# A change to a kernel

A Trainium2 kernel in raw Bass. Each change is traced through the code before it is run; then its result is given, and at the end why.

## The inputs

From the reference program:

~~~python
kernel_name = 'mk_decoder_preln_d2_seqx_r4_bdb4b0'
~~~

The reference program's inputs, by name, type and shape:

~~~text
x: float32 [32, 128, 256]
ctx_1024: float32 [32, 128, 256]
L0_attn_Wq: float32 [256, 256]
L0_attn_bq: float32 [256]
L0_attn_Wk: float32 [256, 256]
L0_attn_bk: float32 [256]
L0_attn_Wv: float32 [256, 256]
L0_attn_bv: float32 [256]
L0_xattn_W_Q: float32 [16, 256, 16]
L0_xattn_W_K: float32 [16, 256, 16]
L0_xattn_W_V: float32 [16, 256, 16]
L0_xattn_g_w: float32 [256, 256]
L0_xattn_g_b: float32 [256]
L0_xattn_out_w: float32 [256, 256]
L0_xattn_out_b: float32 [256]
L0_ffn_Wg: float32 [256, 8]
L0_ffn_W1: float32 [8, 256, 512]
L0_ffn_W2: float32 [8, 256, 512]
L0_ffn_W3: float32 [8, 512, 256]
L1_attn_omega_proj_w: float32 [2016, 256]
L1_attn_omega_proj_b: float32 [2016]
L1_attn_omega_out_w: float32 [256, 64]
L1_attn_omega_out_b: float32 [256]
L1_attn_vq_proj_in_w: float32 [64, 256]
L1_attn_vq_proj_in_b: float32 [64]
L1_attn_vq_proj_out_w: float32 [256, 64]
L1_attn_vq_proj_out_b: float32 [256]
L1_attn_codebook: float32 [64, 64]
L1_attn_omega_mix: float32 []
L1_attn_vq_mix: float32 []
L1_attn_norm_w: float32 [256]
L1_xattn_Wq: float32 [256, 256]
L1_xattn_bq: float32 [256]
L1_xattn_Wk: float32 [256, 16]
L1_xattn_bk: float32 [16]
L1_xattn_Wv: float32 [256, 16]
L1_xattn_bv: float32 [16]
L1_ffn_routing_W: float32 [8, 256]
L1_ffn_expert_bias: float32 [8]
L1_ffn_sW1: float32 [256, 128]
L1_ffn_sb1: float32 [128]
L1_ffn_sW2: float32 [128, 256]
L1_ffn_sb2: float32 [256]
L1_ffn_rW1: float32 [8, 256, 128]
L1_ffn_rb1: float32 [8, 128]
L1_ffn_rW2: float32 [8, 128, 256]
L1_ffn_rb2: float32 [8, 256]
~~~

## The kernel

This version passes the check below. Parts that the changes do not touch are left out, as marked.

~~~python
import concourse.bass as bass
from concourse import mybir
from contextlib import ExitStack
f32 = mybir.dt.float32
f16 = mybir.dt.float16
bf16 = mybir.dt.bfloat16
i32 = mybir.dt.int32
u32 = mybir.dt.uint32
ALU = mybir.AluOpType
ACT = mybir.ActivationFunctionType
AX = mybir.AxisListType.X
B, S, D = 32, 128, 256
P = 128
DC = D // P
GB = 4
GT = GB * S
NG = B // GB
LN_EPS = 1e-5
E = 8
ONES = 32
TERMS = ((0, 0), (0, 1), (1, 0))
NH, HD = 16, 16
# ... lines 23 to 26 left out
    def sb(self, name, shape, dt=f32):
        return self.scope.enter_context(self.nc.sbuf_tensor(self.prefix + name, shape, dt))
    def ps(self, name, shape, dt=f32):
        return self.scope.enter_context(self.nc.psum_tensor(self.prefix + name, shape, dt))
# ... lines 31 to 38 left out
def spread(ap, n):
    return ap.unsqueeze(2).broadcast_to((ap.shape[0], ap.shape[1], n))
def repeat(ap, n):
    return ap.unsqueeze(1).broadcast_to((ap.shape[0], n, ap.shape[1]))
# ... lines 43 to 45 left out
        self.apart, self.apart2, self.both, self.dev, self.devs, self.mean, self.ve = (
            c.sb("rs_" + n, [P, GB]) for n in "apart apart2 both dev devs mean ve".split())
# ... lines 48 to 69 left out
    def __init__(self, c, X, ident, power, turn, used, kept=None):
        self.X, self.ident, self.power, self.turn, self.used = X, ident, power, turn, used
# ... lines 72 to 76 left out
        self.xh = c.sb("xh", [P, DC, GT], f16)
        self.xl = c.sb("xl", [P, DC, GT], f16)
        self.rstd_done = c.sem("ln_rstd_done")
        self.xn_done = c.sem("ln_xn_done")
        self.turned = c.sem("ln_turned")
        self.xh_done = c.sem("xh_done")
        self.xl_done = c.sem("xl_done")
# ... lines 84 to 97 left out
    def transpose(self, pe, g):
        pe.wait_ge(self.xn_done, g * GB + GB)
        for dc in range(DC):
            for b in range(GB):
                last = pe.transpose(self.turn[:, dc, b * S:(b + 1) * S], self.row(g, b)[:, dc * P:(dc + 1) * P],
                                    self.ident[:, :])
        last.then_inc(self.turned, 1)
    def high(self, act, g, first=False):
        act.wait_ge(self.turned, g + 1)
        if not first:
            sem, per = self.used
            act.wait_ge(sem, g * per)
        act.activation(self.xh[:, :, :], self.turn[:, :, :], ACT.Copy).then_inc(self.xh_done, 1)
    def low(self, dve, g):
        dve.wait_ge(self.xh_done, g + 1)
        dve.tensor_tensor(self.xl[:, :, :], self.turn[:, :, :], self.xh[:, :, :], ALU.subtract)\
           .then_inc(self.xl_done, 1)
# ... lines 115 to 129 left out
        self.loaded = {n: c.sem("ahead_" + n) for n in self.sources}
    def held(self, name):
        at, views = 0, []
# ... lines 133 to 142 left out
        self.loaded, self.views, self.factor = ahead.loaded[name], ahead.held(name), factor
        self.parts = [(flat(hi[:]), flat(lo[:])) for hi, lo in parts]
        self.count = len(parts)
        self.high_done, self.low_done = c.sem("weights_high_done"), c.sem("weights_low_done")
    def high(self, act, which=None):
        act.wait_ge(self.loaded, 16 * self.count)
        for n in which or range(self.count):
            act.activation(self.parts[n][0], self.views[n], ACT.Copy, scale=self.factor).then_inc(self.high_done, 1)
    def low(self, dve, which=None):
        for n in which or range(self.count):
            dve.wait_ge(self.high_done, n + 1)
            dve.scalar_tensor_tensor(self.parts[n][1], self.views[n], self.factor, self.parts[n][0],
                                     ALU.mult, ALU.subtract).then_inc(self.low_done, 1)
class SplitLoaded:
    WIDE, RING = 2048, 2
# ... lines 158 to 165 left out
        self.loaded = [c.sem(f"loaded{i}") for i in range(self.RING)]
        self.high_done, self.low_done = c.sem("high_done"), c.sem("low_done")
    def stage(self, n):
        at = n % self.RING * self.WIDE
# ... lines 170 to 175 left out
    def high(self, act):
        for n, (src, hi, lo, factor) in enumerate(self.pieces):
            act.wait_ge(self.loaded[n % self.RING], 16 * (n // self.RING + 1))
            act.activation(hi, self.stage(n), ACT.Copy, scale=factor).then_inc(self.high_done, 1)
    def low(self, dve):
        for n, (src, hi, lo, factor) in enumerate(self.pieces):
            dve.wait_ge(self.high_done, n + 1)
            dve.scalar_tensor_tensor(lo, self.stage(n), factor, hi, ALU.mult, ALU.subtract).then_inc(self.low_done, 1)
def project_features(pe, out, weight, cols, moving, done=None):
    steps = [(dc, a, b) for dc in range(DC) for a, b in TERMS]
    for n, (dc, a, b) in enumerate(steps):
        last = pe.matmul(out, weight[a][:, dc, cols], moving[b][:, dc, :], start=(n == 0), stop=(n == len(steps) - 1))
    return last
def project_tokens(pe, out, weight, cols, still, tokens):
    steps = [(dc, a, b) for dc in range(DC) for a, b in TERMS]
    for n, (dc, a, b) in enumerate(steps):
        last = pe.matmul(out, still[a][:, dc, tokens], weight[b][:, dc, cols], start=(n == 0),
                         stop=(n == len(steps) - 1))
    return last
def softmax_attention(nc, sems, X, ident, power, A, ahead):
    SCALE = 16.0
    HALVES_SCALE = 256.0
    FEATURES = DC * GB
    with ExitStack() as scope:
        c = Core(nc, scope, sems, "a_")
        W = {n: [c.sb(f"w{n}{t}", [P, DC, D], f16) for t in range(2)] for n in "qkv"}
        split = SplitHeld(c, ahead, "softmax_attention", [W[n] for n in "qkv"], SCALE)
# ... lines 203 to 206 left out
        xh, xl = ([c.sb(f"{n}{i}", [P, DC, GT], f16) for i in range(2)] for n in ("xh", "xl"))
# ... lines 208 to 244 left out
        R, later, later_in = A["retention_W"], dict(zip(RETENTION, ahead.held("retention"))), ahead.loaded["retention"]
# ... lines 246 to 248 left out
        with nc.Block() as block:
# ... lines 250 to 469 left out
            def _(act):
# ... lines 471 to 482 left out
                def exp_k(g):
# ... lines 484 to 486 left out
                    for n in range(FEATURES):
                        act.activation(samples(ex["k"])[:, n, :], samples(pC)[:, n, :], ACT.Exp, bias=nb["k"][:, n:n + 1],
                                       scale=1.0 / SCALE).then_inc(s["kexp"], 1)
# ... lines 490 to 508 left out
                def piece_upper(w):
                    def work(n):
                        act.wait_ge(piece_in[w][n % 2], 16 * (n // 2 + 1))
                        if n >= 2:
                            act.wait_ge(piece_out[w][n % 2], 32 * (n // 2))
                        act.activation(ph[w][n % 2][:, :], pf[w][n % 2][:, :], ACT.Copy, scale=HALVES_SCALE)\
                           .then_inc(piece_high[w], 1)
                    return work
# ... lines 517 to 532 left out
                act.activation(bq16[ONES:ONES + 1, :], bq[ONES:ONES + 1, :], ACT.Copy, scale=SCALE).then_inc(s["bias_high"], 1)
# ... lines 534 to 560 left out
def starts(value, n):
    return isinstance(value, int) and value == n
def own_steps(dve, s):
    count = [0]
    def wait(n):
        count[0] += n
# ... lines 567 to 575 stand in the diff
    SCALE = 256.0
    HID = HIDDEN
    HC = HID // P
    with ExitStack() as scope:
        c = Core(nc, scope, sems, "m_")
        owner = c.sb("owner", [P, TILES], i32)
        fetch, deliver = c.sb("fetch", [P, BLOCKS], u32), c.sb("deliver", [P, BLOCKS], u32)
        W1, W2 = ([c.sb(f"w{n}{t}", [P, E, DC, HID], f16) for t in range(2)] for n in (1, 2))
        W3 = [c.sb(f"w3{t}", [P, E, HC, D], f16) for t in range(2)]
        weights = [(A["split_w"][i, t], flat(w[t][:])) for i, w in enumerate((W1, W2, W3)) for t in range(2)]
        with ExitStack() as routing:
            dispatch(nc, Core(nc, routing, sems, "mr_"), X, ident, power, A, ahead, SCALE, weights, owner, fetch,
                     deliver)
        with ExitStack() as tiles:
            expert_tiles(nc, Core(nc, tiles, sems, "mt_"), ahead.area, ident, W1, W2, W3, SCALE, HC, owner, fetch,
                         deliver, A["token_rows"], A["expert_results"], flat(A["L1_attn_Wp"]), A["omega_parts"])
def dispatch(nc, r, X, ident, power, A, ahead, SCALE, weights, owner, fetch, deliver):
    ROWS_RING = 3
    PAIR = 2 * GB
# ... lines 595 to 597 left out
    lower = r.sb("lower", [P, E * E])
    before, ones = r.sb("before", [P, P], f16), r.sb("ones", [P, P], f16)
    tile_start = r.sb("tile_start", [P, TILES])
# ... lines 601 to 603 left out
    apart, apart2, both, dev, devs, mean, ve, rstd, shift = (
        r.sb(n, [P, B]) for n in "apart apart2 both dev devs mean ve rstd shift".split())
    rows = [r.sb(f"rows{i}", [P, GB, D]) for i in range(ROWS_RING)]
    xh, xl = ([r.sb(f"{n}{i}", [P, DC, GT], f16) for i in range(2)] for n in ("xh", "xl"))
    low, val, first, masked, second, picked = (
        r.sb(n, [P, B, E]) for n in "low val first masked second picked".split())
    at = masked
    chosen16 = r.sb("chosen16", [P, B, E], f16)
    top, best, top2, best2, ex, tot = (r.sb(n, [P, B]) for n in "top best top2 best2 ex tot".split())
# ... lines 613 to 619 stand in the diff
    held = [r.sb(f"held{i}", [P, PER, 2, BLOCKS], f16) for i in range(2)]
    second_choice, kept, token, unused, target = (
        r.sb(n, [P, BLOCKS]) for n in "second_choice kept token unused target".split())
    turn = [r.ps(f"turn{i}", [P, DC, GT]) for i in range(2)]
    logits = r.ps("logits", [P, 512])[:, 0:B * E].rearrange("p (b e) -> p b e", e=E)
    counts = r.ps("counts", [P, 512])[:, 0:(B + 1) * E].rearrange("p (b e) -> p b e", e=E)
    inverse = r.ps("inverse", [P, 512])[:, 0:2 * BLOCKS].rearrange("p (a n) -> p a n", a=2)
# ... lines 627 to 633 left out
    with nc.Block() as block:
        @block.sync
        def _(sp):
            for t, n in ((tile_start, "tile_start"), (lanes, "lanes"), (turns, "turns"), (behind, "behind_expert")):
# ... lines 638 to 644 left out
        def _(pe):
            def transpose(g):
                pe.wait_ge(s["xn"], GB * (g + 1))
                if g >= 2:
                    pe.wait_ge(s["xl"], g - 1)
                for dc in range(DC):
                    for b in range(GB):
                        last = pe.transpose(turn[g % 2][:, dc, b * S:(b + 1) * S],
                                            rows[g % ROWS_RING][:, b, dc * P:(dc + 1) * P], ident[:, :])
                last.then_inc(s["turned"], 1)
# ... lines 655 to 668 left out
            pe.matmul(counts[:, 0:B, :], before[:, :], chosen16[:, :, :], start=True, stop=False,
                      skip_group_check=True)
# ... lines 671 to 683 left out
        def _(act):
            def norm(g):
# ... lines 686 to 689 left out
                for b in range(g * GB, g * GB + GB):
                    act.activation(rows[g % ROWS_RING][:, b % GB, :], X[:, b, :], ACT.Identity,
                                   scale=rstd[:, b:b + 1], bias=shift[:, b:b + 1]).then_inc(s["xn"], 1)
            def high(g):
                act.wait_ge(s["turned"], g + 1)
                if g >= 2:
                    act.wait_ge(s["logits_done"], g - 1)
                act.activation(xh[g % 2][:, :, :], turn[g % 2][:, :, :], ACT.Copy).then_inc(s["xh"], 1)
# ... lines 698 to 742 left out
        def _(dve):
            wait = own_steps(dve, s["step"])
            def step(instruction):
                instruction.then_inc(s["step"], 1)
                wait(1)
# ... lines 748 to 801 left out
            dve.tensor_reduce(top2[:, :], masked[:, :, :], AX, ALU.max).then_inc(s["top2_ready"], 1)
            dve.wait_ge(s["top2_ready"], 1)
            earliest(val, best2, second, masked, spread(top2[:, :], E))
            dve.tensor_tensor(chosen16[:, :, :], first[:, :, :], second[:, :, :], ALU.add).then_inc(s["chosen_ready"], 1)
            dve.wait_ge(s["exp"], 1)
            step(dve.tensor_scalar(tot[:, :], ex[:, :], 1.0, None, ALU.add))
            step(dve.reciprocal(part[:, 0, :], tot[:, :]))
            step(dve.tensor_tensor(part[:, 1, :], part[:, 0, :], ex[:, :], ALU.mult))
# ... lines 810 to 822 stand in the diff
            ROUND = 1.5 * 2.0 ** 23
            step(dve.tensor_scalar(block_f[:, :, :], slot_f[:, :, :], 1.0 / P, 0.5 / P - 0.5, ALU.mult, ALU.add))
            step(dve.tensor_scalar(block_f[:, :, :], block_f[:, :, :], ROUND, ROUND, ALU.add, ALU.subtract))
            step(dve.tensor_copy(block16[:, :], block_f[:, :, :].rearrange("p k b -> p (k b)")))
            step(dve.scalar_tensor_tensor(lane16[:, :], block_f[:, :, :].rearrange("p k b -> p (k b)"), -float(P),
                                          slot_f[:, :, :].rearrange("p k b -> p (k b)"), ALU.mult, ALU.add))
            for n in range(CHUNKS):
                mine = slice(n * PER, (n + 1) * PER)
                if n >= 2:
                    dve.wait_ge(s["inverted"], n - 1)
                dve.tensor_tensor(in_block[n % 2][:, :, :], repeat(lanes[:, 0:BLOCKS], PER),
                                  spread(block16[:, mine], BLOCKS), ALU.is_equal).then_inc(s["in_block"], 1)
                dve.tensor_tensor(in_lane[n % 2][:, :, :], repeat(lanes[:, :], PER),
                                  spread(lane16[:, mine], P), ALU.is_equal).then_inc(s["in_lane"], 1)
# ... lines 837 to 844 stand in the diff
            step(dve.tensor_scalar(second_choice[:, :], inverse[:, 1, :], 64.0, None, ALU.is_ge))
            step(dve.scalar_tensor_tensor(kept[:, :], second_choice[:, :], -64.0, inverse[:, 1, :], ALU.mult, ALU.add))
            step(dve.scalar_tensor_tensor(token[:, :], inverse[:, 0, :], float(B), kept[:, :], ALU.mult, ALU.add))
            step(dve.tensor_scalar(fetch[:, :], token[:, :], -1.0, 0.0, ALU.add, ALU.max))
            step(dve.scalar_tensor_tensor(unused[:, :], token[:, :], 0.0, spare[:, :], ALU.is_equal, ALU.mult))
            step(dve.scalar_tensor_tensor(target[:, :], second_choice[:, :], float(B * S), token[:, :], ALU.mult, ALU.add))
            step(dve.scalar_tensor_tensor(deliver[:, :], target[:, :], -1.0, unused[:, :], ALU.add, ALU.add))
def expert_tiles(nc, c, area, ident, W1, W2, W3, SCALE, HC, owner, fetch, deliver, rows,
                 results, omega, omega_parts):
    HALF = HC // 2
    BLK = TILE // P
    INPUTS = 4
    turn = c.ps("turn", [P, DC, TILE])
    pU, pV = ([c.ps(f"{n}{i}", [P, HALF, TILE]) for i in range(2)] for n in ("pU", "pV"))
    pY = c.ps("pY", [P, BLK, D])
    xin = [c.sb(f"xin{i}", [P, BLK, D]) for i in range(INPUTS)]
    yout = [c.sb(f"yout{i}", [P, BLK, D]) for i in range(2)]
    xh, xl = ([c.sb(f"{n}{i}", [P, DC, TILE], f16) for i in range(2)] for n in ("xh", "xl"))
    sg, t_, h = ([area[:, (2 * n + i) * HALF * TILE:(2 * n + i + 1) * HALF * TILE].rearrange(
        "p (a t) -> p a t", a=HALF) for i in range(2)] for n in range(3))
# ... lines 865 to 879 stand in the diff
    with nc.Block() as block:
        @block.sync
        def _(sp):
            for n in range(len(pieces) + PIECES_IN_FLIGHT):
                if n >= PIECES_IN_FLIGHT:
                    m = n - PIECES_IN_FLIGHT
                    sp.wait_ge(piece_low, m + 1)
                    for t, half in enumerate((ph, pl)):
# ... lines 888 to 895 left out
        def _(pool):
# ... lines 897 to 911 stand in the diff
                gather(n)
            for n in range(TILES):
# ... lines 914 to 929 stand in the diff
            def up(n, p, half, e, first):
                pe.wait_ge(xl_done, n + 1)
                if not first:
                    pe.wait_ge(h_done, 2 * n - 1 + half)
                for ps, W, sem in ((pU, W1, u_done), (pV, W2, v_done)):
                    steps = [(dc, x, y) for dc in range(DC) for x, y in TERMS]
                    for j in range(HALF):
                        cols = slice((half * HALF + j) * P, (half * HALF + j + 1) * P)
# ... lines 938 to 941 left out
            def down(n, half, e, first):
                pe.wait_ge(hl_done, 2 * n + half + 1)
                if half == 0 and not first:
                    pe.wait_ge(y_copied, n)
                for j in range(HALF):
                    for a in range(BLK):
                        for m, (x, y) in enumerate(TERMS):
                            last = pe.matmul(pY[:, a, :], (hh, hl)[x][half][:, j, a * P:(a + 1) * P],
                                             W3[y][:, e, half * HALF + j, :],
# ... lines 951 to 976 stand in the diff
                    act.wait_ge(t_done, 2 * n - 1 + half)
                act.activation(sg[half][:, :, :], pU[half][:, :, :], ACT.Sigmoid, scale=1.0 / SCALE).then_inc(sg_done, 1)
            def hidden_high(n, half, first):
                act.wait_ge(h_done, 2 * n + half + 1)
                if not first:
                    act.wait_ge(down_done, 2 * n - 1 + half)
                act.activation(hh[half][:, :, :], h[half][:, :, :], ACT.Copy).then_inc(hh_done, 1)
            def result(n, k, p, old):
                act.wait_ge(down_done, 2 * n + 2)
# ... lines 986 to 991 stand in the diff
                if n >= PIECES_IN_FLIGHT:
                    act.wait_ge(piece_out[i], 32 * (n // PIECES_IN_FLIGHT))
                act.activation(ph[i][:, :], pf[i][:, :], ACT.Copy, scale=OMEGA_SCALE).then_inc(piece_high, 1)
            def step(n, k, p, age):
                sigmoid(n, 0, age == 0)
# ... lines 997 to 1018 stand in the diff
                    dve.wait_ge(hl_done, 2 * n - 1 + half)
                dve.tensor_tensor(t_[half][:, :, :], pU[half][:, :, :], sg[half][:, :, :], ALU.mult).then_inc(t_done, 1)
                dve.wait_ge(t_done, 2 * n + half + 1)
                dve.wait_ge(v_done, 2 * n + half + 1)
                dve.scalar_tensor_tensor(h[half][:, :, :], t_[half][:, :, :], 1.0 / SCALE / SCALE, pV[half][:, :, :],
                                         ALU.mult, ALU.mult).then_inc(h_done, 1)
            def hidden_low(n, half):
                dve.wait_ge(hh_done, 2 * n + half + 1)
                dve.tensor_tensor(hl[half][:, :, :], h[half][:, :, :], hh[half][:, :, :], ALU.subtract)\
                   .then_inc(hl_done, 1)
# ... lines 1029 to 1038 stand in the diff
                dve.scalar_tensor_tensor(pl[i][:, :], pf[i][:, :], OMEGA_SCALE, ph[i][:, :], ALU.mult, ALU.subtract)\
# ... lines 1040 to 1048 stand in the diff
    RET = QK * QK * SCALE
    UNIT = 4
    UNITS = GB * NH // UNIT
    ROWS = 3 * HD
    HALVES = 3
# ... lines 1054 to 1060 left out
    with ExitStack() as scope:
        c = Core(nc, scope, sems, "r_")
        W = A["retention_W"]
# ... lines 1064 to 1074 left out
        stored = {n: [c.sem(f"{n}_stored{i}") for i in range(2)] for n in "qk"}
        loaded = {n: [c.sem(f"{n}_loaded{i}") for i in range(HALVES)] for n in "qk"}
# ... lines 1077 to 1079 left out
        rows = c.sb("bias_rows", [P, 2 * D], f16)
# ... lines 1081 to 1084 left out
        xh, xl = (c.sb(n, [P, DC, GT], f16) for n in ("xh", "xl"))
        ch, cl = ([c.sb(f"{n}{i}", [P, DC, GT], f16) for i in range(2)] for n in ("ch", "cl"))
        turned = {n: c.sb(n + "turned", [P, DC, GT]) for n in "qk"}
# ... lines 1088 to 1090 left out
        split = {n: c.sb(n + "split", [P, 2, DC, GT], f16) for n in "qk"}
# ... lines 1092 to 1107 left out
        def whole(t):
            return t[:, :, :, :].rearrange("p h b t -> p (h b t)").bitcast(f32)
# ... lines 1110 to 1280 left out
                def step(t):
                    n = unit(t, 0)
                    if n is not None:
                        score(n)
                    m = sample(t, 2)
                    if m is not None:
                        weigh(m)
                    m = sample(t, 5)
                    if m is not None:
                        unturn(m)
                    for a in range(2):
                        for at, work in ((-42, project_k), (-38, turn_rows), (-30, project_gate), (-28, project_q),
                                         (-24, project_v), (28, turn_gated), (32, project_out)):
                            g = due(t, at + a)
                            if g is not None:
                                work(g, a)
# ... lines 1297 to 1313 left out
                    dve.tensor_tensor(xl[:, :, :], turning(g)[:, :, :], xh[:, :, :], ALU.subtract).then_inc(s["xl"], 1)
# ... lines 1315 to 1403 left out
                def high(n, g):
                    act.wait_ge(s[n + "_added"], DC * (g + 1))
                    if g > 0:
                        act.wait_ge(stored[n][(g - 1) % 2], 64 * ((g - 1) // 2 + 1))
                    act.activation(split[n][:, 0, :, :], turned[n][:, :, :], ACT.Copy).then_inc(s[n + "h"], 1)
# ... lines 1409 to 1543 left out
    base = (np.arange(0, HD, 2, dtype=f) + f(0.4 * HD)) / f(1.4 * HD)
    powers = (np.arange(-(S // 2), S - S // 2, dtype=f) / f(512.0))[:, None]
    scale = base[None, :] ** powers
# ... lines 1547 to 1560 left out
def lie_rotation(nc, sems, X, ident, power, A, ahead):
    PSCALE, HSCALE, GSCALE, WSCALE = 16.0, 64.0, 16.0, 256.0
    PAIR = 2 * GB
    HALF = B // 2
# ... lines 1565 to 1572 left out
        apart, apart2, both, dev, mean, ve, rstd, shift = (
            c.sb(n, [P, B]) for n in "apart apart2 both dev mean ve rstd shift".split())
# ... lines 1575 to 1590 left out
        at = 3 * WIDE
        for n, rows, width in (("vq", B, LD), ("vsq", B, LD), ("csq", CODES, LD), ("bo2", B, D), ("vnorm", B, LD), ("cnorm", CODES, LD), ("vT", LD, B),
                               ("cT", LD, CODES), ("sc", B, CODES), ("eq", B, CODES), ("val", B, CODES), ("hot", B, CODES),
                               ("hotT", CODES, B), ("dif", B, LD), ("vqo", B, LD), ("vqoT", LD, B), ("sh1", B, D),
                               ("shifted", B, D), ("shift16_0", B, D // 2), ("shift16_1", B, D // 2)):
# ... lines 1596 to 1618 left out
        pV = banks[3][:, 512:1024]
# ... lines 1620 to 1622 left out
        pY = [banks[n][:, :].rearrange("p (b d) -> p b d", b=GB) for n in (1, 2)]
# ... lines 1624 to 1764 left out
                def high(g):
                    act.wait_ge(s["turned"], g + 1)
                    act.activation(hT[0][:, g * GT:(g + 1) * GT], pT[:, g % 2, :], ACT.Copy).then_inc(s["high"], 1)
# ... lines 1768 to 1841 left out
                wait = own_steps(dve, s["step"])
                def step(ins):
                    ins.then_inc(s["step"], 1)
                    wait(1)
# ... lines 1846 to 1880 left out
                def low(g):
                    tokens = each(g * GT, GT)
                    dve.wait_ge(s["high"], g + 1)
                    dve.tensor_tensor(hT[1][:, tokens], pT[:, g % 2, :], hT[0][:, tokens], ALU.subtract)\
                       .then_inc(s["low"], 1)
# ... lines 1886 to 2018 left out
def one_key_attention(nc, sems, X, ident, power, A, ahead):
    SCALE = 256.0
# ... lines 2021 to 2025 left out
    RING = 8
# ... lines 2027 to 2040 left out
    with ExitStack() as scope:
# ... lines 2042 to 2045 left out
        split = SplitHeld(c, ahead, "mqa", [Wq, Wk, Wv], SCALE)
# ... lines 2047 to 2063 left out
        xh, xl = (c.sb(n, [P, DC, GT], f16) for n in ("xh", "xl"))
# ... lines 2065 to 2068 left out
        rows = c.sb("bias_rows", [P, width], f16)
# ... lines 2070 to 2084 left out
        PAIR = 2 * GB
# ... lines 2086 to 2104 left out
        def whole(t):
            return t[:, :, :, :].rearrange("p c b t -> p (c b t)").bitcast(f32)
# ... lines 2107 to 2385 left out
                def low(g, dc):
                    dve.wait_ge(s["xh"], DC * g + dc + 1)
                    dve.tensor_tensor(xl[:, dc, :], pP[:, dc, :], xh[:, dc, :], ALU.subtract).then_inc(s["xl"], 1)
# ... lines 2389 to 2431 left out
                wait = own_steps(dve, e["step"])
# ... lines 2433 to 2666 left out
                def step(i, u):
                    g = due(i, u, -48)
                    if g is not None:
                        power_of_var(g)
                    if (i, u) == (NG - 2, 5):
                        pool.wait_ge(e["ve"], 1)
                        pool.tensor_tensor(e_rstd[:, :], e_ve[:, :], power[:, 0:PAIR], ALU.pow).then_inc(e["rstd"], 1)
                    m = sample(i, u, ADD_AT)
                    if m is not None:
                        add(m)
# ... lines 2677 to 2679 left out
def moe_silu(nc, sems, X, ident, power, A, ahead):
    SCALE = 256.0
    TINY = 1e-30
    N = E + 1
    RING = 3
    PAIR = 2 * GB
# ... lines 2686 to 2689 left out
    CF = 64
# ... lines 2691 to 2696 left out
    with ExitStack() as scope:
        c = Core(nc, scope, sems, "s_")
        r = Core(nc, scope, sems, "sr_")
        pU = [c.ps(f"pU{i}", [P, GT]) for i in range(RING)]
        pY = c.ps("pY", [P, GB, D])
        turn = r.ps("turn", [P, DC, GT])
# ... lines 2703 to 2710 left out
        W1 = [c.sb(f"w1{t}", [P, N, DC, P], f16) for t in range(2)]
        W2 = [c.sb(f"w2{t}", [P, N, D], f16) for t in range(2)]
# ... lines 2713 to 2721 left out
        hh, hl = ([c.sb(f"{n}{i}", [P, GT], f16) for i in range(RING)] for n in ("hh", "hl"))
        stat = r.sb("stat", [P, B, 6])
        apart, apart2, both, dev, devs, mean, ve, rstd, shift = (
            r.sb(n, [P, B]) for n in "apart apart2 both dev devs mean ve rstd shift".split())
        rows = [r.sb(f"rows{i}", [P, GB, D]) for i in range(2)]
        lg, ab, ex, u, um, ln, lnt, quo, l1p, l1px, pos, sp, act_, picked, val, first, masked, second, chosen = (
            r.sb(n, [P, PAIR, E]) for n in "lg ab ex u um ln lnt quo l1p l1px pos sp act picked val first masked second "
                                           "chosen".split())
# ... lines 2730 to 2732 left out
        parts = r.sb("parts", [P, PAIR, CF], f16)
        share_out = r.sb("share_out", [PAIR * E, P])
        split = SplitHeld(c, ahead, "moe_silu", [Wg, W1, W2, b2], SCALE)
# ... lines 2736 to 2741 left out
        u_done, h_done, hc_done, hh_done, hl_done, down_done, y_added, stored = (
            c.sem(n) for n in "u_done h_done hc_done hh_done hl_done down_done y_added stored".split())
# ... lines 2744 to 2750 left out
        with nc.Block() as block:
# ... lines 2752 to 2800 left out
                def transpose(g):
                    pe.wait_ge(s["xn"], GB * (g - 1))
                    if g > 2:
                        pe.wait_ge(s["xl"], g - 2)
                    for dc in range(DC):
                        for b in range(GB):
                            last = pe.transpose(turn[:, dc, b * S:(b + 1) * S], rows[g % 2][:, b, dc * P:(dc + 1) * P],
                                                ident[:, :])
                    last.then_inc(s["turned"], 1)
# ... lines 2810 to 2840 left out
                def down(k):
                    g, j = divmod(k, N)
                    pe.wait_ge(hl_done, k + 1)
                    if j == N - 1:
                        pe.wait_ge(s["cf"], g + 1)
                    for b in range(GB):
                        if j == 0 and g > 0 and b % 2 == 0:
                            pe.wait_ge(y_added, 2 * g - 1 + b // 2)
                        for n, (x, y) in enumerate(TERMS):
                            last = pe.matmul(pY[:, b, :], (hh, hl)[x][k % RING][:, b * S:(b + 1) * S], W2[y][:, j, :],
                                             start=(j == 0 and n == 0 and b % 2 == 0), stop=False, skip_group_check=True)
                        if j == N - 1:
                            at = (g * GB + b) * S
                            last = pe.matmul(pY[:, b, :], cfT[:, at:at + S], b2_rows[0:CF, :], start=False, stop=False,
                                             skip_group_check=True)
                    last.then_inc(down_done, 1)
# ... lines 2857 to 2914 left out
                def high(k):
                    act.wait_ge(hc_done, k + 1)
                    if k >= RING:
                        act.wait_ge(down_done, k - RING + 1)
                    act.activation(hh[k % RING][:, :], hc[k % RING][:, :], ACT.Copy).then_inc(hh_done, 1)
# ... lines 2920 to 2940 left out
            def _(dve):
                wait = own_steps(dve, s["step"])
                def step(instruction):
                    instruction.then_inc(s["step"], 1)
                    wait(1)
# ... lines 2946 to 3038 left out
                def low(k):
                    dve.wait_ge(hh_done, k + 1)
                    if k >= RING:
                        dve.wait_ge(down_done, k - RING + 1)
                    dve.tensor_tensor(hl[k % RING][:, :], hc[k % RING][:, :], hh[k % RING][:, :], ALU.subtract)\
                       .then_inc(hl_done, 1)
# ... lines 3045 to 3078 left out
def load_input(nc, sems, X, ident, power, zeros, A, ahead, first):
    with ExitStack() as scope:
# ... lines 3081 to 3083 left out
        with nc.Block() as block:
            @block.sync
            def _(sp):
                for h, landed in enumerate(x_in):
                    sp.dma_start(X[:, h * X_PART:(h + 1) * X_PART, :],
                                 A["x"][:, h * X_PART:(h + 1) * X_PART, :]).then_inc(landed, 16)
# ... lines 3090 to 3101 left out
def decoder(nc, A, out, stages):
    with ExitStack() as whole:
        c = Core(nc, whole, [], "")
        X = c.sb("X", [P, B, D])
# ... lines 3106 to 3108 left out
                "lie": lie_rotation, "mqa": one_key_attention, "moe_silu": moe_silu}
        sems = []
# ... lines 3111 to 3117 stand in the diff
        A["split_w"] = nc.dram_tensor("split_w", (3, 2, P, E * DC * HIDDEN), f16, kind="Internal").ap()
        A["ctx_parts"] = nc.dram_tensor("ctx_parts", (2, NG, P, DC * GT), f16, kind="Internal").ap()
# ... lines 3120 to 3138 left out
def layout(inputs):
# ... lines 3140 to 3150 left out
            d[f"L0_attn_b{n}"] = columns(a[f"L0_attn_b{n}"])
    d["L0_ffn_Wg"] = rows(a["L0_ffn_Wg"])
# ... lines 3153 to 3159 stand in the diff
    d["behind_expert"] = (E - np.arange(E)).astype(np.float32)
    d["spare"] = np.ascontiguousarray((2 * B * S + 1 + np.arange(BLOCKS * P)).reshape(BLOCKS, P).T.astype(np.float32))
# ... lines 3162 to 3207 left out
    low = np.arange(P) // (3 * E) % 2 == 1
# ... lines 3209 to 3222 left out
~~~

## The check

Each version is built for the chip and then run in the instruction-level simulator with its race detector on. The run must end, and the outputs must be finite and agree with the reference within bounds. A version can fail by a data race, a semaphore race, a deadlock, NaN or inf, wrong values, a read of memory that it has not written, or a refusal by the build. The simulator fills memory that was never written with NaN and refuses most reads of bytes that still belong to an earlier tile.

## Change 1, to the kernel above

~~~diff
--- before.py
+++ after.py
@@ -567,9 +567,12 @@
         dve.wait_ge(s, count[0])
     return wait
 TILE = 2 * P
-TILES = (2 * B * S + E * (TILE - 1)) // TILE
+FULL = -(-(2 * B * S - E * (TILE - 1)) // TILE)
+REST = 2 * B * S - FULL * TILE
+SMALL = (REST + E * (P - 1)) // P
+TILES = FULL + SMALL
 STEPS = B * S // TILE
-BLOCKS = TILES * TILE // P
+BLOCKS = FULL * TILE // P + SMALL
 CHUNKS = 4
 HIDDEN = 512
 def moe_swiglu(nc, sems, X, ident, power, A, ahead):
@@ -613,7 +616,10 @@
     slot_f, block_f = r.sb("slot_f", [P, 2, B]), r.sb("block_f", [P, 2, B])
     block16, lane16 = r.sb("block16", [P, 2 * B], f16), r.sb("lane16", [P, 2 * B], f16)
     more, ahead_of = r.sb("more", [P, E, STEPS]), r.sb("ahead_of", [P, E, E])
-    total, need, need_before, base = (r.sb(n, [P, E]) for n in "total need need_before base".split())
+    total, full, small, in_full, left, small_base, jump = (
+        r.sb(n, [P, E]) for n in "total full small in_full left small_base jump".split())
+    edges = r.sb("edges", [P, 2, E])
+    past = r.sb("past", [P, B, E])
     passed, owner_f = r.sb("passed", [P, TILES, E - 1]), r.sb("owner_f", [P, TILES])
     in_lane = [r.sb(f"in_lane{i}", [P, PER, P], f16) for i in range(2)]
     in_block = [r.sb(f"in_block{i}", [P, PER, BLOCKS], f16) for i in range(2)]
@@ -810,13 +816,27 @@
             dve.wait_ge(s["masks"], 2)
             dve.wait_ge(s["counted"], 1)
             step(dve.tensor_copy(total[:, :], counts[:, B, :]))
-            step(dve.tensor_tensor(more[:, :, :], spread(total[:, :], STEPS), repeat(tile_start[:, 0:STEPS], E), ALU.is_gt))
-            step(dve.tensor_reduce(need[:, :], more[:, :, :], AX, ALU.add))
-            step(dve.tensor_tensor(ahead_of[:, :, :], lower[:, :].rearrange("p (e f) -> p e f", e=E),
-                                   repeat(need[:, :], E), ALU.mult))
-            step(dve.tensor_reduce(need_before[:, :], ahead_of[:, :, :], AX, ALU.add))
-            step(dve.tensor_scalar(base[:, :], need_before[:, :], float(TILE), None, ALU.mult))
-            step(dve.tensor_tensor(at[:, :, :], counts[:, 0:B, :], repeat(base[:, :], B), ALU.add))
+            triangle = lower[:, :].rearrange("p (e f) -> p e f", e=E)
+            step(dve.tensor_tensor(more[:, :, :], spread(total[:, :], STEPS), repeat(tile_start[:, 1:STEPS + 1], E), ALU.is_ge))
+            step(dve.tensor_reduce(full[:, :], more[:, :, :], AX, ALU.add))
+            step(dve.tensor_tensor(ahead_of[:, :, :], triangle, repeat(full[:, :], E), ALU.mult))
+            step(dve.tensor_reduce(edges[:, 0, :], ahead_of[:, :, :], AX, ALU.add))
+            step(dve.tensor_tensor(edges[:, 1, :], edges[:, 0, :], full[:, :], ALU.add))
+            step(dve.tensor_scalar(edges[:, :, :], edges[:, :, :], float(FULL), float(TILE), ALU.min, ALU.mult))
+            step(dve.tensor_tensor(in_full[:, :], edges[:, 1, :], edges[:, 0, :], ALU.subtract))
+            step(dve.scalar_tensor_tensor(left[:, :], total[:, :], float(FULL * TILE), in_full[:, :], ALU.add, ALU.subtract))
+            parts = REST // P
+            step(dve.tensor_tensor(more[:, :, 0:parts], spread(left[:, :], parts),
+                                   repeat(tile_start[:, FULL:FULL + parts], E), ALU.is_gt))
+            step(dve.tensor_reduce(small[:, :], more[:, :, 0:parts], AX, ALU.add))
+            step(dve.tensor_tensor(ahead_of[:, :, :], triangle, repeat(small[:, :], E), ALU.mult))
+            step(dve.tensor_reduce(small_base[:, :], ahead_of[:, :, :], AX, ALU.add))
+            step(dve.tensor_scalar(small_base[:, :], small_base[:, :], float(P), float(FULL * TILE), ALU.mult, ALU.add))
+            step(dve.tensor_tensor(jump[:, :], small_base[:, :], edges[:, 1, :], ALU.subtract))
+            step(dve.tensor_tensor(past[:, :, :], counts[:, 0:B, :], repeat(in_full[:, :], B), ALU.is_ge))
+            step(dve.tensor_tensor(past[:, :, :], past[:, :, :], repeat(jump[:, :], B), ALU.mult))
+            step(dve.tensor_tensor(at[:, :, :], counts[:, 0:B, :], repeat(edges[:, 0, :], B), ALU.add))
+            step(dve.tensor_tensor(at[:, :, :], at[:, :, :], past[:, :, :], ALU.add))
             for k, one in enumerate((first, second)):
                 step(dve.tensor_tensor(picked[:, :, :], at[:, :, :], one[:, :, :], ALU.mult))
                 step(dve.tensor_reduce(slot_f[:, k, :], picked[:, :, :], AX, ALU.add))
@@ -837,8 +857,9 @@
                 dve.wait_ge(s["in_block"], n + 1)
                 dve.tensor_tensor(held[n % 2][:, :, 1, :], in_block[n % 2][:, :, :], spread(turns[:, mine], BLOCKS),
                                   ALU.mult).then_inc(s["held_turn"], 1)
-            step(dve.tensor_tensor(passed[:, :, :], spread(tile_start[:, :], E - 1), repeat(base[:, 1:E], TILES),
-                                   ALU.is_ge))
+            for tiles, bounds in ((slice(0, FULL), edges[:, 0, 1:E]), (slice(FULL, TILES), small_base[:, 1:E])):
+                step(dve.tensor_tensor(passed[:, tiles, :], spread(tile_start[:, tiles], E - 1),
+                                       repeat(bounds, tiles.stop - tiles.start), ALU.is_ge))
             step(dve.tensor_reduce(owner_f[:, :], passed[:, :, :], AX, ALU.add))
             step(dve.tensor_copy(owner[:, :], owner_f[:, :]))
             dve.wait_ge(s["inverted"], CHUNKS)
@@ -865,15 +886,24 @@
     hh, hl = ([c.sb(f"{n}{i}", [P, HALF, TILE], f16) for i in range(2)] for n in ("hh", "hl"))
     loaded = [c.sem(f"loaded{i}") for i in range(INPUTS)]
     stored = [c.sem(f"stored{i}") for i in range(2)]
-    (turned, xh_done, xl_done, u_done, v_done, sg_done, t_done, h_done, hh_done, hl_done, down_done, y_copied) = (
+    (turned, xh_done, xl_done, u_done, v_done, sg_done, t_done, h_done, hh_done, hl_done, down_done, y_copied,
+     h_turned) = (
         c.sem(n) for n in "turned xh_done xl_done u_done v_done sg_done t_done h_done hh_done hl_done down_done "
-                          "y_copied".split())
+                          "y_copied h_turned".split())
     OMEGA_SCALE, WIDE, PIECES_IN_FLIGHT, FIRST_PIECE, TILES_PER_PIECE = 16.0, 1024, 2, 3, 4
     pieces = [slice(at, at + WIDE) for at in range(0, omega.shape[1], WIDE)]
     pf = [c.sb(f"pf{i}", [P, WIDE]) for i in range(PIECES_IN_FLIGHT)]
     ph, pl = ([c.sb(f"{n}{i}", [P, WIDE], f16) for i in range(PIECES_IN_FLIGHT)] for n in ("ph", "pl"))
     piece_in, piece_out = ([c.sem(f"{n}{i}") for i in range(PIECES_IN_FLIGHT)] for n in ("piece_in", "piece_out"))
     piece_high, piece_low = c.sem("piece_high"), c.sem("piece_low")
+    def blocks(n):
+        return [2 * n, 2 * n + 1] if n < FULL else [FULL * BLK + n - FULL]
+    def landed(n, ring):
+        return 16 * sum(len(blocks(m)) for m in range(n % ring, n + 1, ring))
+    def items(n):
+        return 2 * (n + 1) if n < FULL else 2 * FULL + n - FULL + 1
+    def whole(t):
+        return t[:, :, :].rearrange("p a t -> p (a t)")
     def piece_due(n):
         i, rest = divmod(n - FIRST_PIECE, TILES_PER_PIECE)
         return i if rest == 0 and 0 <= i < len(pieces) else None
@@ -897,15 +927,13 @@
             def gather(n):
                 if n >= INPUTS:
                     pool.wait_ge(turned, n - INPUTS + 1)
-                for a in range(BLK):
-                    at = n * BLK + a
+                for a, at in enumerate(blocks(n)):
                     pool.indirect_dma_start(xin[n % INPUTS][:, a, :], None, rows[:, :],
                                             bass.IndirectOffsetOnAxis(ap=fetch[:, at:at + 1], axis=0))\
                         .then_inc(loaded[n % INPUTS], 16)
             def scatter(n):
                 pool.wait_ge(y_copied, n + 1)
-                for a in range(BLK):
-                    at = n * BLK + a
+                for a, at in enumerate(blocks(n)):
                     pool.indirect_dma_start(results[:, :], bass.IndirectOffsetOnAxis(ap=deliver[:, at:at + 1], axis=0),
                                             yout[n % 2][:, a, :], None).then_inc(stored[n % 2], 16)
             for n in range(INPUTS):
@@ -914,16 +942,16 @@
                 scatter(n)
                 if n + INPUTS < TILES:
                     gather(n + INPUTS)
-            for i in range(2):
-                pool.wait_ge(stored[i], 16 * BLK * len(range(i, TILES, 2)))
+            for n in (TILES - 2, TILES - 1):
+                pool.wait_ge(stored[n % 2], landed(n, 2))
         @block.tensor
         def _(pe):
             def transpose(n):
-                pe.wait_ge(loaded[n % INPUTS], 16 * BLK * (n // INPUTS + 1))
+                pe.wait_ge(loaded[n % INPUTS], landed(n, INPUTS))
                 if n > 0:
                     pe.wait_ge(xl_done, n)
                 for dc in range(DC):
-                    for a in range(BLK):
+                    for a in range(len(blocks(n))):
                         last = pe.transpose(turn[:, dc, a * P:(a + 1) * P], xin[n % INPUTS][:, a, dc * P:(dc + 1) * P],
                                             ident[:, :])
                 last.then_inc(turned, 1)
@@ -951,26 +979,70 @@
                                              start=half == 0 and j == 0 and a == 0 and m == 0, stop=False,
                                              skip_group_check=True)
                 last.then_inc(down_done, 1)
+            def up_small(n, e):
+                k = n - FULL
+                q = 2 * FULL + k
+                pe.wait_ge(xl_done, n + 1)
+                pe.wait_ge(h_done, q - 1)
+                if k >= 2:
+                    pe.wait_ge(hl_done, q - 1)
+                for ps, W, sem in ((pU, W1, u_done), (pV, W2, v_done)):
+                    steps = [(dc, x, y) for dc in range(DC) for y, x in TERMS]
+                    for m, (dc, x, y) in enumerate(steps):
+                        last = pe.matmul(whole(ps[k % 2]), (xh, xl)[y][n % 2][:, dc, 0:P], W[x][:, e, dc, :], start=(m == 0),
+                                         stop=(m == len(steps) - 1))
+                    last.then_inc(sem, 1)
+            def turn_hidden(n):
+                k = n - FULL
+                pe.wait_ge(h_done, 2 * FULL + k + 1)
+                for j in range(HC):
+                    at = slice(j * P, (j + 1) * P)
+                    last = pe.transpose(whole(pU[k % 2])[:, at], whole(h[k % 2])[:, at], ident[:, :])
+                last.then_inc(h_turned, 1)
+            def down_small(n, e):
+                k = n - FULL
+                pe.wait_ge(hl_done, 2 * FULL + k + 1)
+                pe.wait_ge(y_copied, max(n - 1, FULL))
+                for j in range(HC):
+                    for m, (x, y) in enumerate(TERMS):
+                        last = pe.matmul(pY[:, k % 2, :], whole((hh, hl)[x][k % 2])[:, j * P:(j + 1) * P], W3[y][:, e, j, :],
+                                         start=j == 0 and m == 0, stop=False, skip_group_check=True)
+                last.then_inc(down_done, 1)
             transpose(0)
             before = None
-            for n in range(TILES):
+            for n in range(FULL):
                 e = pe.value_load(owner[0:1, n:n + 1], min_val=0, max_val=E - 1)
                 up(n, n % 2, 0, e, n == 0)
                 if n > 0:
                     down(n - 1, 1, before, False)
-                if n + 1 < TILES:
-                    transpose(n + 1)
+                transpose(n + 1)
                 up(n, n % 2, 1, e, n == 0)
                 down(n, 0, e, n == 0)
                 before = e
-            down(TILES - 1, 1, before, False)
+            second = None
+            for n in range(FULL, TILES):
+                e = pe.value_load(owner[0:1, n:n + 1], min_val=0, max_val=E - 1)
+                up_small(n, e)
+                if n == FULL:
+                    down(FULL - 1, 1, before, False)
+                else:
+                    turn_hidden(n - 1)
+                if n + 1 < TILES:
+                    transpose(n + 1)
+                if n >= FULL + 2:
+                    down_small(n - 2, second)
+                second, before = before, e
+            turn_hidden(TILES - 1)
+            down_small(TILES - 2, second)
+            down_small(TILES - 1, before)
         @block.scalar
         def _(act):
             def high(n, p, old):
+                wide = P * len(blocks(n))
                 act.wait_ge(turned, n + 1)
                 if old:
-                    act.wait_ge(v_done, 2 * n - 2)
-                act.activation(xh[p][:, :, :], turn[:, :, :], ACT.Copy).then_inc(xh_done, 1)
+                    act.wait_ge(v_done, items(n - 2))
+                act.activation(xh[p][:, :, 0:wide], turn[:, :, 0:wide], ACT.Copy).then_inc(xh_done, 1)
             def sigmoid(n, half, first):
                 act.wait_ge(u_done, 2 * n + half + 1)
                 if not first:
@@ -986,6 +1058,22 @@
                 if old:
                     act.wait_ge(stored[p], 16 * BLK * k)
                 act.activation(yout[p][:, :, :], pY[:, :, :], ACT.Copy, scale=1.0 / SCALE).then_inc(y_copied, 1)
+            def sigmoid_small(n):
+                k = n - FULL
+                q = 2 * FULL + k
+                act.wait_ge(u_done, q + 1)
+                act.wait_ge(t_done, q - 1)
+                act.activation(sg[k % 2][:, :, :], pU[k % 2][:, :, :], ACT.Sigmoid, scale=1.0 / SCALE).then_inc(sg_done, 1)
+            def hidden_high_small(n):
+                k = n - FULL
+                act.wait_ge(h_turned, k + 1)
+                act.wait_ge(down_done, 2 * FULL + k - 1)
+                act.activation(hh[k % 2][:, :, :], pU[k % 2][:, :, :], ACT.Copy).then_inc(hh_done, 1)
+            def result_small(n):
+                k = n - FULL
+                act.wait_ge(down_done, 2 * FULL + k + 1)
+                act.wait_ge(stored[n % 2], landed(n - 2, 2))
+                act.activation(yout[n % 2][:, 0, :], pY[:, k % 2, :], ACT.Copy, scale=1.0 / SCALE).then_inc(y_copied, 1)
             def piece_upper(n):
                 i = n % PIECES_IN_FLIGHT
                 act.wait_ge(piece_in[i], 16 * (n // PIECES_IN_FLIGHT + 1))
@@ -997,22 +1085,37 @@
                 hidden_high(n, 0, age == 0)
                 if age > 0:
                     result(n - 1, k - 1 + p, 1 - p, not starts(n, 1) and not starts(n, 2))
-                if not starts(n, TILES - 1):
-                    high(n + 1, 1 - p, age > 0)
+                high(n + 1, 1 - p, age > 0)
                 sigmoid(n, 1, age == 0)
                 hidden_high(n, 1, age == 0)
             nc.scalar.preload_act_table(ACT.Sigmoid)
             high(0, 0, False)
-            for n in range(TILES):
+            for n in range(FULL):
                 step(n, n // 2, n % 2, min(n, 2))
                 if piece_due(n) is not None:
                     piece_upper(piece_due(n))
-            result(TILES - 1, (TILES - 1) // 2, 0, True)
+            for n in range(FULL, TILES):
+                sigmoid_small(n)
+                if n == FULL:
+                    result(FULL - 1, (FULL - 1) // 2, (FULL - 1) % 2, True)
+                else:
+                    hidden_high_small(n - 1)
+                if n + 1 < TILES:
+                    high(n + 1, (n + 1) % 2, True)
+                if n >= FULL + 2:
+                    result_small(n - 2)
+                if piece_due(n) is not None:
+                    piece_upper(piece_due(n))
+            hidden_high_small(TILES - 1)
+            result_small(TILES - 2)
+            result_small(TILES - 1)
         @block.vector
         def _(dve):
             def low(n, p):
+                wide = P * len(blocks(n))
                 dve.wait_ge(xh_done, n + 1)
-                dve.tensor_tensor(xl[p][:, :, :], turn[:, :, :], xh[p][:, :, :], ALU.subtract).then_inc(xl_done, 1)
+                dve.tensor_tensor(xl[p][:, :, 0:wide], turn[:, :, 0:wide], xh[p][:, :, 0:wide], ALU.subtract)\
+                   .then_inc(xl_done, 1)
             def gate(n, half, first):
                 dve.wait_ge(sg_done, 2 * n + half + 1)
                 if not first:
@@ -1029,10 +1132,24 @@
             def step(n, k, p, age):
                 gate(n, 0, age == 0)
                 hidden_low(n, 0)
-                if not starts(n, TILES - 1):
-                    low(n + 1, 1 - p)
+                low(n + 1, 1 - p)
                 gate(n, 1, age == 0)
                 hidden_low(n, 1)
+            def gate_small(n):
+                k = n - FULL
+                q, i = 2 * FULL + k, k % 2
+                dve.wait_ge(sg_done, q + 1)
+                dve.wait_ge(hl_done, q - 1)
+                dve.tensor_tensor(t_[i][:, :, :], pU[i][:, :, :], sg[i][:, :, :], ALU.mult).then_inc(t_done, 1)
+                dve.wait_ge(t_done, q + 1)
+                dve.wait_ge(v_done, q + 1)
+                dve.scalar_tensor_tensor(h[i][:, :, :], t_[i][:, :, :], 1.0 / SCALE / SCALE, pV[i][:, :, :], ALU.mult,
+                                         ALU.mult).then_inc(h_done, 1)
+            def hidden_low_small(n):
+                k = n - FULL
+                dve.wait_ge(hh_done, 2 * FULL + k + 1)
+                dve.tensor_tensor(hl[k % 2][:, :, :], pU[k % 2][:, :, :], hh[k % 2][:, :, :], ALU.subtract)\
+                   .then_inc(hl_done, 1)
             def piece_lower(n):
                 i = n % PIECES_IN_FLIGHT
                 dve.wait_ge(piece_high, n + 1)
@@ -1040,9 +1157,17 @@
                    .then_inc(piece_low, 1)
             low(0, 0)
             for n in range(TILES):
-                step(n, n // 2, n % 2, min(n, 2))
+                if n < FULL:
+                    step(n, n // 2, n % 2, min(n, 2))
+                else:
+                    gate_small(n)
+                    if n > FULL:
+                        hidden_low_small(n - 1)
+                    if n + 1 < TILES:
+                        low(n + 1, (n + 1) % 2)
                 if piece_due(n - 1) is not None:
                     piece_lower(piece_due(n - 1))
+            hidden_low_small(TILES - 1)
 def retention(nc, sems, X, ident, power, A, ahead):
     SCALE = 256.0
     QK = 16.0
@@ -3111,7 +3236,7 @@
         zeros = c.sb("zeros", [P, D])
         part = c.sb("part", [P, 2, B])
         A = dict(A, out=out, token_parts=part, zeros=zeros[:, :])
-        for n, rows in (("token_rows", B * S), ("expert_results", 2 * B * S + TILES * TILE)):
+        for n, rows in (("token_rows", B * S), ("expert_results", 2 * B * S + BLOCKS * P)):
             A[n] = nc.dram_tensor(n, (rows, D), f32, kind="Internal").ap()
         for n in "qk":
             A[n + "_bounce"] = nc.dram_tensor(n + "_bounce", (2, 2, NH, DC, HD // 2, GT), f16, kind="Internal").ap()
@@ -3153,7 +3278,7 @@
     for n in ("W1", "W2", "W3"):
         w = a[f"L0_ffn_{n}"]
         d[f"L0_ffn_{n}"] = np.ascontiguousarray(w.reshape(E, w.shape[1] // P, P, -1).transpose(2, 0, 1, 3))
-    d["tile_start"] = (np.arange(TILES) * TILE).astype(np.float32)
+    d["tile_start"] = np.concatenate([np.arange(FULL) * TILE, FULL * TILE + np.arange(SMALL) * P]).astype(np.float32)
     d["lanes"] = np.arange(P).astype(np.float16)
     d["place"] = np.arange(P).astype(np.float32)[:, None]
     d["turns"] = (np.arange(B)[None, :] + 1 + 64 * np.arange(2)[:, None]).reshape(-1).astype(np.float16)
~~~

### Trace

1. Hunks in order.
- Constants: FULL, REST, SMALL, TILES, BLOCKS.
- dispatch tiles: `total full small in_full left small_base jump`, `edges`, `past`.
- Slot arithmetic on DVE rewritten; `more`, `tile_start`, `at`.
- `passed` written in two slices.
- New semaphore `h_turned`; helpers `blocks`, `landed`, `items`, `whole`.
- gather, scatter and final waits use `blocks` and `landed`.
- PE: `transpose` narrowed; `up_small`, `turn_hidden` (into pU), `down_small` (into `pY[:, k % 2, :]`); new order.
- ACT: `high` narrowed; `sigmoid_small`, `hidden_high_small`, `result_small`.
- DVE: `low` narrowed; `gate_small`, `hidden_low_small`.
- DRAM `expert_results` size; host `tile_start`.

2. Numbers. 2·B·S = 8192 and E·255 = 2040, so FULL = ceil(6152/256) = 25. REST = 8192 − 6400 = 1792, SMALL = (1792+1016)//128 = 21, TILES = 46, BLOCKS = 71 (formerly 78), parts = 14, STEPS = 16. `inverse` takes 142 of 512 columns. dispatch gains about 1 KiB for `past` and loses more in `held` and `in_block`, which scale with BLOCKS. expert_tiles allocates no new buffer.

3. Slot arithmetic. `tile_start[1:17]` = 256..4096, so `full` = floor(total/256). The sum of `full` is at least 25, so all 25 full tiles fill after the clamp. The sum of `total − in_full` is 1792. `left` = 6400 + remainder is compared with `tile_start[25:39]` = 6400 + 128j, which gives ceil(remainder/128), at most 14. The sum of `small` is at most 21. For count ≥ in_full, slot = count + edges0 + small_base − edges1 = small_base + count − in_full, as wanted. Owner is the number of bounds ≤ tile start; experts with no tiles share the next bound and are passed over. Every new tile is written by a `step` before it is read.

4. PSUM layout. HALF = 2, so `turn`, each pU and pV, and `pY` are [P,2,256] fp32 = 2048 bytes, one bank each, six in all. `pY[:, 0, :]` and `pY[:, 1, :]` are therefore the two halves of one bank, across all 128 partitions. `up_small` writes 512 columns, which fits one bank. Its term pairs (weight x, row y) are (0,0), (1,0), (0,1), the same three.

5. Counts. After the full tiles u, v, sg, t, h, hh, hl and down each stand at 50; small tile k makes each 51+k. y_copied is 25 after `result(24)`, and `result_small(n)` makes it n+1. `items(24)` = 50 and `items(25)` = 51. `landed(25,4)` covers m = 1..21 (six tiles, two blocks each) plus 25: 16·13 = 208, which matches the gathers. `result(24,12,0)` waits on `stored[0]` ≥ 384, scatters 0..22.

6. pU and pV reuse. `up_small` k=0 waits h_done ≥ 49, the gate of tile 24 half 0, which is the last reader of pU[0] and pV[0]; its sigmoid precedes it through sg_done. k=1 waits on 50 for pU[1]. k=2 waits hl_done ≥ 51 = `hidden_low_small(25)`, the last reader of the turned pU[0], which itself follows hh_done 51. `turn_hidden(25)` waits h_done ≥ 51, so the sigmoid and gate reads of pU[0] are complete. ACT and DVE reads of pU[i] are chained by sg_done and hh_done. Closed.

7. SBUF reuse. `sigmoid_small` waits t_done ≥ q−1, the previous reader of sg[i]. `gate_small` waits hl_done ≥ q−1. For k=0 that is the h[0] reader of tile 24; for k=2 it implies h_turned ≥ 1, the PE read of h[0]. `hidden_high_small(k)` waits down_done ≥ 49+k, the last reader of hh[k%2]; hl inherits this through hh_done. `high(n+1)` waits v_done ≥ items(n−1), the readers of xh of that parity. Only columns 0:128 and `xin[:, 0, :]` are written and read for small tiles, so nothing unwritten is read.

8. Can the orders deadlock? PE trip 25: up_small(25), down(24,1), transpose(26). ACT trip 25: sigmoid_small(25), result(24), high(26). PE trip 27: up_small(27) needs hl 51, which comes from DVE trip 26, after hh 51 from ACT trip 26, after turn_hidden(25) in PE trip 26. transpose(28) needs xl_done 28 from DVE trip 26 and gather(28), issued after scatter(24). down_small(25) needs y_copied ≥ max(24,25) = 25. Trip 28: transpose(29) needs gather(29), after scatter(25), after result_small(25) in ACT trip 27, which needs only down_small(25) and high(28). Trip 45 and the tail keep this pattern. No cycle appears. `second, before = before, e` gives `second` = e25 in trip 27, the right expert.

9. Does anything keep ACT's read of one half of pY apart from PE's write of the other? `down_small(n)` waits `y_copied ≥ max(n - 1, FULL)`. n=26 waits for 25, which is `result(24)`, not `result_small(25)` (26). n=27 waits for 26, which is `result_small(25)`, the same half. At byte level the same half is guarded; the other half is not guarded by this line.

10. Indirect order inside the loop. down_small(26) stands in PE trip 28 after `turn_hidden(27)` and `transpose(29)` and waits hl_done ≥ 52. transpose(29) waits `loaded[1]` for gather(29). Pool issues that gather after `pool.wait_ge(y_copied, 26)` in scatter(25), so result_small(25) has completed. In general down_small(n−2) follows transpose(n+1), gather(n+1), scatter(n−3) and y_copied ≥ n−2, which is result_small(n−3). This holds through trip 44.

11. Trip 45 has no transpose, since n+1 = TILES. down_small(43) waits hl_done ≥ 69 and y_copied ≥ 42. hl 69 = hidden_low_small(43), after hidden_high_small(43) in ACT trip 44, which comes before result_small(42) in that trip. `up_small(45)` waits xl_done ≥ 46, after high(45), also before result_small(42). `turn_hidden(44)` waits h_done ≥ 70, after sigmoid_small(44), earlier still. So result_small(42), reading half 1 (k=17), is unordered with down_small(43) writing half 0.

12. Tail. down_small(44) (k=19, half 1) waits hl_done ≥ 70 and y_copied ≥ 43. `turn_hidden(45)` traces back to sigmoid_small(45), and hl 70 to hidden_high_small(44); both precede result_small(43), which reads half 0, so that pair is unordered too. down_small(45) waits hl_done ≥ 71, after hidden_high_small(45), which ACT issues just before result_small(44). ACT then starts reading half 1 as soon as down_done reaches 70 and the store wait passes, while PE starts writing half 0 once DVE finishes hidden_low_small(45), with y_copied ≥ 44 only.

13. What that means. The Trainium skill, "PSUM — Partial Sum Buffer", states that a TensorE write and a ScalarE read in one bank and quadrant collide even at disjoint columns, and that guards must go by bank. The `start=True` clearing of the bank's bits harms no data, since the other half's group has ended in PE program order. In the old code `down` waited `y_copied ≥ n` for the whole bank.

14. Weighing. Counts, slot arithmetic, byte-level reuse and ordering close, and no deadlock, unwritten read or illegal operand shows. The fault found is the unordered pair of `result_small(n-1)` and `down_small(n)` on the single pY bank, first at tiles 42/43 and then at 43/44 and 44/45. The missing order holds on every schedule; overlap in time is possible, not certain. If the detector judges by bytes only, the run would pass. The forecast is a PSUM bank conflict.

Verdict before the run: it fails with a data race (chance of passing: 40 in 100).

### Result

The version failed with a data race.

~~~text
PsumBankConflict: PSUM bank conflict (core 0): PE WRITE(mt_pY) and the earlier Activation READ(mt_pY) both use PSUM bank 5, partitions 0-31, and nothing orders them: the earlier instruction is Activation instruction #722 and engine PE is only synchronized with Activation instructions through #721.
Prior Instruction I-15789 : ACT Activation wait:S[mt_stored0]>=544 out=[dt.float32@mt_yout0_set:[[512, 128], [1, 256]]] in=[dt.float32@mt_pY_set+256:[[512, 128], [1, 256]], 0, 0.00390625, 0] func=ActivationFunctionType.Copy  update:S[mt_y_copied]++1
Current Instruction I-14974 :  PE Matmult out=[dt.float32@mt_pY_set:[[512, 128], [1, 256]]] in=[dt.float16@m_w30_set:R[PE_tmp_14972][[8192, 128], [1, 256]], dt.float16@mt_hh0_set:[[512, 128], [1, 128]]] start_tensor_calc=True stop_tensor_calc=False tile_size=(128, 128) tile_position=(0, 0) 
~~~

## Trying a fix

Step 11 found this fault: Activation #722, waiting `mt_stored0` >= 544 and reading `mt_pY_set+256`, is `result_small(42)`; PE's start matmul with `mt_hh0` is `down_small(43)`. Its `y_copied` wait of 42 must be 43, and every small tile needs the whole-bank count `n`.

~~~diff
--- before.py
+++ after.py
@@ -1003,5 +1003,5 @@
                 k = n - FULL
                 pe.wait_ge(hl_done, 2 * FULL + k + 1)
-                pe.wait_ge(y_copied, max(n - 1, FULL))
+                pe.wait_ge(y_copied, n)
                 for j in range(HC):
                     for m, (x, y) in enumerate(TERMS):
~~~

`down_small(n)` now follows `result_small(n-1)`, or `result(24)` at n = 25, so no read of the pY bank is open when PE writes it. The new risk is a deadlock. In the tail `down_small(45)` needs `result_small(44)`, which needs `hidden_high_small(45)`, `down_small(44)` and scatter 42; all their PE work stands earlier. The pU, pV and turn banks are guarded by waits on their last readers. A hidden numeric slip remains the main doubt. Chance of passing: 89 in 100.

The patched version passed the check.

The run confirms that ordering PE by `y_copied` ≥ n clears the bank conflict and that the new waits do not deadlock; the patched version was not run on a chip. It is a cure. By steps 8 and 10 `down_small(25)` to `down_small(42)` already had this order, so what is given up is the overlap of `down_small` 43, 44 and 45 with the copy of the other half.

## Why change 1 failed

`pY = c.ps("pY", [P, BLK, D])` fills one bank, and the rule is the one of the message and of the Trainium skill, "PSUM — Partial Sum Buffer": two engines in one bank and quadrant must be ordered, even at disjoint columns. By that page a chip raises status 1004 and can return wrong data where the accesses overlap in time (not run). Before the change, `down` waited `y_copied, n`, which covered the whole bank.

The trace in hindsight. Step 11 decided it, built on steps 4, 9 and 10. One clause is false, without effect: step 8 says `result_small(25)` "needs only down_small(25) and high(28)"; it also waits `stored[1]` ≥ `landed(23, 2)` = 384. The result settles step 14's doubt: for two engines in PSUM the detector judges by bank and quadrant, not by bytes. The pairs 43/44 and 44/45 of step 12 are not reported, and the patched version orders both by the same wait. Step 3 rested on left-out lines for `lower` and `counts`, step 2 on the unprinted `PER`.

To carry over. When a change double-buffers a matmul output by slicing one PSUM tensor, compute whether the slices share a 2 KiB bank in the same 32-partition quadrant, and if so check that the PE write is ordered, directly or through other waits, against the other engine's read of either slice. Run the last trips by hand, where a skipped prefetch such as `transpose(n + 1)` removes an indirect order.
